# A change to a kernel

A Trainium2 kernel in raw Bass. Each change is traced through the code before it is run; then its result is given, and at the end why.

## The inputs

From the reference program:

~~~python
kernel_name = 'mk_xattn_ffn_d1_seqx_r4_8832a4'
~~~

The reference program's inputs, by name, type and shape:

~~~text
x: float32 [16, 128, 256]
ctx_1024: float32 [16, 128, 256]
L0_xattn_w_q: float32 [256, 256]
L0_xattn_b_q: float32 [256]
L0_xattn_w_k: float32 [256, 256]
L0_xattn_b_k: float32 [256]
L0_xattn_w_v: float32 [256, 256]
L0_xattn_b_v: float32 [256]
L0_xattn_w_o: float32 [256, 256]
L0_xattn_b_o: float32 [256]
L0_ffn_W_fc: float32 [1024, 256]
L0_ffn_W_proj: float32 [256, 1024]
~~~

## The kernel

This version passes the check below. Parts that the changes do not touch are left out, as marked.

~~~python
import concourse.bass as bass
from concourse import mybir
from contextlib import ExitStack
def layout():
    batches, seq, model, heads, ffn = 16, 128, 256, 16, 1024
    return batches, seq, model, heads, model // heads, ffn
def xattn_ffn_program(nc, x, ctx_t, wq_t, wk_t, wv_t, wo_t, wfc_t, wproj_t, qk_bias, b_v, b_o, out):
    F32, F32R = mybir.dt.float32, mybir.dt.float32r
    BF16, F16, I32 = mybir.dt.bfloat16, mybir.dt.float16, mybir.dt.int32
    ALU = mybir.AluOpType
    ACT = mybir.ActivationFunctionType
    AX = mybir.AxisListType
    B, S, D, H, DH, F = layout()
    P = 128
    GB = 4
    G = B // GB
    GT = GB * S
    C = D // P
    FC = F // P
    HC = H // C
    HQ = 4
    NQ = H // HQ
    PARTS = 3
    Q_ROWS = [0, 0, 0, 1, 1, 2]
    K_ROWS = [0, 1, 2, 0, 1, 0]
    ROWS = len(Q_ROWS) * DH
    ROWS_M = ROWS + PARTS
    VW = PARTS * DH + 1
    STEPS, BETA, THRESHOLD = 5, 0.9, 1.0
    EPS = 1e-5
    SCALE = DH ** -0.5
    GQ = GB * NQ
    T_STATS1, T_NORM1, T_XT = -21, -20, -19
    T_QK = [-17, -16, -14, -13]
    T_CTX, T_V = -15, [-12, -10]
    T_S1, T_MSPLIT, T_MT = -8, -5, -4
    T_XB = -8
    T_OEV, T_OT, T_OP = 5, 6, 7
    T_STATS2, T_NORM2, T_XT2 = 20, 21, 23
    T_G, T_H, T_Y = 25, 27, 41
    T_LIF, T_SPT = [[42, 43, 44, 45, 46], [42, 43, 45, 47, 49]], [47, 52]
    QUARTERS = range(T_STATS1, (G - 1) * GQ + T_SPT[-1] + 1)
    def at(u, start, step, count):
        i, rest = divmod(u - start, step)
        return i if rest == 0 and 0 <= i < count else None
    def group_at(u, start):
        return at(u, start, GQ, G)
    ctx = ExitStack()
    with ctx:
        def sb(name, shape, dt):
            return ctx.enter_context(nc.sbuf_tensor(name, shape, dt))
        def pb(name, shape, dt):
            return ctx.enter_context(nc.psum_tensor(name, shape, dt))
        def sem(name):
            return ctx.enter_context(nc.semaphore(name))
        X = sb("X", [P, B, D], F32)
        xn = sb("xn", [P, GB, D], F32)
# ... lines 58 to 62 left out
        Q = sb("Q", [P, 2, H, GT], BF16)
        K = sb("K", [P, 2, H, GT], BF16)
        V = sb("V", [P, 2, GB, H, VW], BF16)
# ... lines 66 to 70 left out
        prob = sb("prob", [P, 2, HQ * S], F32)
        prob_hi, prob_lo = prob[:, :, :].bitcast(BF16)[:, :, 1::2], prob[:, :, :].bitcast(F16)[:, :, 0::2]
# ... lines 73 to 78 left out
        h_f32 = sb("h_f32", [P, GT], F32)
        h_hi = sb("h_hi", [P, 2, GT], F32R)
        h_lo = sb("h_lo", [P, 2, GT], F32R)
        y_in = sb("y_in", [P, C, GT], F32)
        neg_mem = sb("neg_mem", [P, C, GT], F32)
        fired_now = sb("fired_now", [P, C, GT], BF16)
        spikes = sb("spikes", [P, C, GT], BF16)
        w_sizes = [("q", C, D), ("k", C, D), ("v", C, D), ("o", C, D), ("fc", C, F), ("proj", FC, D)]
        W_hi = {n: sb(f"w_{n}_hi", [P, c, w], F32R) for n, c, w in w_sizes}
        W_lo = {n: sb(f"w_{n}_lo", [P, c, w], F32R) for n, c, w in w_sizes}
        room = {"q": Q, "k": Q, "v": Q, "o": Q, "fc": Q, "proj": K}
        place = {"q": 0, "k": 512, "v": 1024, "o": 1536, "fc": 2048, "proj": 0}
        W_raw = {}
        for n, c, w in w_sizes:
            flat = room[n][:, 1, :, :].rearrange("p h t -> p (h t)").bitcast(F32)
            W_raw[n] = flat[:, place[n]:place[n] + c * w].rearrange("p (c w) -> p c w", c=c)
# ... lines 95 to 97 left out
        ident = sb("ident", [P, P], F32)
        ident_bf = sb("ident_bf", [P, P], BF16)
        stats = sb("stats", [P, GB, 6], F32)
        mean_var = sb("mean_var", [P, GB, 2], F32)
        stats2 = sb("stats2", [P, GB, 6], F32)
        mean_var2 = sb("mean_var2", [P, GB, 2], F32)
        var_eps = sb("var_eps", [P, 2, GB], F32)
        guess = sb("guess", [P, 2, GB], I32)
        rstd = sb("rstd", [P, 2, GB], F32)
# ... lines 107 to 112 left out
        p_y = [pb(f"p_y{m}", [P, GT], F32) for m in range(C)]
# ... lines 114 to 121 left out
        w_lo_done = {n: sem(f"w_lo_{n}") for n, _, _ in w_sizes}
        ident_step, ident_done, ones_done = sem("ident_step"), sem("ident_done"), sem("ones_done")
        dve_step, pool_step, act_step = sem("dve_step"), sem("pool_step"), sem("act_step")
        rstd1_done, rstd2_done = sem("rstd1_done"), sem("rstd2_done")
        xn_done, xn2_done = sem("xn_done"), sem("xn2_done")
        xt_done, xt_hi, xt_lo = sem("xt_done"), sem("xt_hi"), sem("xt_lo")
        ctx_hi, ctx_lo = sem("ctx_hi"), sem("ctx_lo")
        qk_done, qk_a, qk_r, qk_b, qk_c = (sem(n) for n in ("qk_done", "qk_a", "qk_r", "qk_b", "qk_c"))
        stacked = [sem("stacked0"), sem("stacked1")]
        v_done, v_r, v_a, v_r2, v_b, v_c = (sem(n) for n in ("v_done", "v_r", "v_a", "v_r2", "v_b", "v_c"))
        s_done, max_done, msplit_done = sem("s_done"), sem("max_done"), sem("msplit_done")
        mt_done, mcopy_done, mrow_in = sem("mt_done"), sem("mcopy_done"), sem("mrow_in")
        st_done, exp_done, plo_done, pv_done = sem("st_done"), sem("exp_done"), sem("plo_done"), sem("pv_done")
        att_done, ot_done, ot_hi, ot_lo = sem("att_done"), sem("ot_done"), sem("ot_hi"), sem("ot_lo")
        o_done, xb_done, x1_done = sem("o_done"), sem("xb_done"), sem("x1_done")
        xt2_done, xt2_hi, xt2_lo = sem("xt2_done"), sem("xt2_hi"), sem("xt2_lo")
        g_done, h_hi_done, h_lo_done, h_done = sem("g_done"), sem("h_hi_done"), sem("h_lo_done"), sem("h_done")
        y_done, spt_done, fin_done = sem("y_done"), sem("spt_done"), sem("fin_done")
        spk_done = [sem("spk_done0"), sem("spk_done1")]
        out_done = sem("out_done")
        block = ctx.enter_context(nc.Block())
        @block.sync
        def _(sp):
            def load_x(g):
                sp.dma_start(X[:, GB * g:GB * (g + 1), :],
                             x[GB * g:GB * (g + 1), :, :].rearrange("b s d -> s b d")).then_inc(x_in[g], 16)
            def load_w(n, w):
                sp.dma_start(W_raw[n], w.rearrange("(c p) w -> p c w", p=P)).then_inc(w_in[n], 16)
            def load_ctx(g):
                if g:
                    sp.wait_ge(ctx_hi, g)
                    sp.wait_ge(ctx_lo, g)
                sp.dma_start(ctx_raw[:, :, :], ctx_t[:, GT * g:GT * (g + 1)].rearrange("(c p) t -> p c t", p=P))\
                    .then_inc(ctx_in, 16)
            load_x(0)
            load_w("q", wq_t)
            load_ctx(0)
            load_w("k", wk_t)
            sp.dma_start(bias_qk[:, :], qk_bias).then_inc(bias_in, 16)
            load_w("v", wv_t)
            sp.dma_start(bias_v[:, :], b_v.partition_broadcast(P)).then_inc(bias_in, 16)
            sp.dma_start(bias_o[:, :], b_o.partition_broadcast(P)).then_inc(bias_in, 16)
            load_w("o", wo_t)
            load_w("fc", wfc_t)
            load_w("proj", wproj_t)
            for g in range(1, G):
                load_x(g)
            for u in QUARTERS:
                for i, start in enumerate(T_QK):
                    g = group_at(u, start)
                    if g is None:
                        continue
                    c = 2 * C * g + i
                    m = i % C
                    dst, rows = (Q, Q_ROWS) if i < C else (K, K_ROWS)
                    if g == 1 and i == 0:
                        for n, _, _ in w_sizes:
                            sp.wait_ge(w_hi_done[n], 1)
                            sp.wait_ge(w_lo_done[n], 1)
                    if g >= 2 and i == 0:
                        sp.wait_ge(st_done, GQ * (g - 1))
                    for part, ready in enumerate((qk_a, qk_b, qk_c)):
                        sp.wait_ge(ready, c + 1)
                        for r, p in enumerate(rows):
                            if p == part:
                                sp.dma_start(dst[DH * r:DH * (r + 1), g % 2, HC * m:HC * (m + 1), :],
                                             parts[:, c % 2, part, :]).then_inc(stacked[c % 2], 16)
                g = group_at(u, T_CTX)
                if g is not None and g + 1 < G:
                    load_ctx(g + 1)
                for m in range(C):
                    g = group_at(u, T_SPT[m])
                    if g is not None:
                        sp.wait_ge(fin_done, C * g + m + 1)
                        sp.dma_start(out[GB * g:GB * (g + 1), :, P * m:P * (m + 1)].rearrange("b s d -> s b d"),
                                     X[:, GB * g:GB * (g + 1), P * m:P * (m + 1)]).then_inc(out_done, 16)
            sp.wait_ge(out_done, 16 * C * G)
        @block.gpsimd
        def _(pool):
            steps = [0]
            def step(ins):
                steps[0] += 1
                ins.then_inc(pool_step, 1)
                pool.wait_ge(pool_step, steps[0])
            def split_lo(n):
                pool.wait_ge(w_hi_done[n], 1)
                nc.gpsimd.tensor_tensor(W_lo[n][:, :, :], W_raw[n], W_hi[n][:, :, :].bitcast(F32),
                                        ALU.subtract).then_inc(w_lo_done[n], 1)
            def membrane(g, t):
                m = 1
                n, y, fired, s = neg_mem[:, m, :], y_in[:, m, :], fired_now[:, m, :], spikes[:, m, :]
                if t == 0:
                    pool.wait_ge(y_done, C * g + m + 1)
                    step(nc.gpsimd.tensor_scalar(n, y, -1.0, None, ALU.mult))
                    step(nc.gpsimd.tensor_scalar(fired, n, -THRESHOLD, None, ALU.is_lt))
                    if g:
                        pool.wait_ge(spt_done, C * g)
                    step(nc.gpsimd.tensor_scalar(s, n, -THRESHOLD, None, ALU.is_lt))
                    return
                step(nc.gpsimd.tensor_scalar(n, n, BETA, None, ALU.mult))
                step(nc.gpsimd.tensor_tensor(n, n, y, ALU.subtract))
                step(nc.gpsimd.tensor_tensor(n, n, fired, ALU.add))
                step(nc.gpsimd.tensor_scalar(fired, n, -THRESHOLD, None, ALU.is_lt))
                last = nc.gpsimd.tensor_tensor(s, s, fired, ALU.add)
                if t == STEPS - 1:
                    last.then_inc(spk_done[m], 1)
                else:
                    step(last)
            step(nc.gpsimd.memset(ident[:, :], 0.0))
            nc.gpsimd.affine_select(out=ident[:, :], in_=ident[:, :], compare_op=ALU.not_equal, fill=1.0,
                                    base=0, pattern=[[-1, P]], channel_multiplier=1).then_inc(ident_done, 1)
            for u in QUARTERS:
                n = at(u, T_MSPLIT, NQ, B)
                if n is not None:
                    pool.wait_ge(max_done, NQ * (n + 1))
                    if n:
                        pool.wait_ge(mt_done, n)
                    m = row_max[:, n % 2, :]
                    step(nc.gpsimd.tensor_scalar(m_rest[:, :], m, -1.0, None, ALU.mult))
                    step(nc.gpsimd.tensor_scalar(m_parts[:, 0, :], m_rest[:, :], 1.0, None, ALU.mult))
                    step(nc.gpsimd.tensor_tensor(m_rest[:, :], m_rest[:, :], m_parts[:, 0, :], ALU.subtract))
                    step(nc.gpsimd.tensor_scalar(m_parts[:, 1, :], m_rest[:, :], 1.0, None, ALU.mult))
                    nc.gpsimd.tensor_tensor(m_parts[:, 2, :], m_rest[:, :], m_parts[:, 1, :],
                                            ALU.subtract).then_inc(msplit_done, 1)
                g = group_at(u, T_NORM1)
                if g is not None:
                    pool.wait_ge(rstd1_done, g + 1)
                    if g:
                        pool.wait_ge(xt_done, C * g)
                    if g >= 3:
                        pool.wait_ge(xt2_done, C * (g - 2))
                    for k in range(GB):
                        nc.gpsimd.tensor_scalar(xn[:, k, :], X[:, GB * g + k, :], mean_var[:, k, 0:1],
                                                rstd[:, 0, k:k + 1], ALU.subtract, ALU.mult).then_inc(xn_done, 1)
                g = group_at(u, T_NORM2)
                if g is not None:
                    pool.wait_ge(rstd2_done, g + 1)
                    if g:
                        pool.wait_ge(xt2_done, C * g)
                    pool.wait_ge(xt_done, C * min(g + 3, G))
                    for k in range(GB):
                        nc.gpsimd.tensor_scalar(xn[:, k, :], X[:, GB * g + k, :], mean_var2[:, k, 0:1],
                                                rstd[:, 1, k:k + 1], ALU.subtract, ALU.mult).then_inc(xn2_done, 1)
                for i, start in enumerate(T_QK):
                    g = group_at(u, start + 1)
                    if g is not None:
                        c = 2 * C * g + i
                        pool.wait_ge(qk_b, c + 1)
                        nc.gpsimd.tensor_tensor(parts[:, c % 2, 2, :], qk_rest[:, c % 2, :],
                                                parts[:, c % 2, 1, :], ALU.subtract).then_inc(qk_c, 1)
                g = group_at(u, T_CTX)
                if g is not None:
                    pool.wait_ge(ctx_hi, g + 1)
                    nc.gpsimd.tensor_tensor(op_lo[:, :, :], ctx_raw[:, :, :], op_hi[:, :, :].bitcast(F32),
                                            ALU.subtract).then_inc(ctx_lo, 1)
                for v in range(2):
                    g = group_at(u, T_V[v] + 1)
# ... lines 279 to 287 left out
                    if g is not None:
# ... lines 289 to 291 left out
                        for k in range(2):
                            pool.wait_ge(v_b, 2 * i + k + 1)
                            nc.gpsimd.tensor_tensor(dst[:, k, :, 2 * DH + 1:VW], rest[:, k],
                                                    dst[:, k, :, DH + 1:2 * DH + 1],
                                                    ALU.subtract).then_inc(v_c, 1)
                g = group_at(u, T_XB)
                if g is not None:
                    if g == 0:
                        pool.wait_ge(bias_in, 48)
                    pool.wait_ge(xn_done, GB * (g + 1))
                    for k in range(GB):
                        nc.gpsimd.tensor_tensor(X[:, GB * g + k, :], X[:, GB * g + k, :], bias_o[:, :],
                                                ALU.add).then_inc(xb_done, 1)
                if u == T_S1:
                    split_lo("fc")
                    split_lo("proj")
                for t in range(STEPS):
                    g = group_at(u, T_LIF[1][t])
                    if g is not None:
                        membrane(g, t)
        @block.scalar
        def _(act):
            steps = [0]
            def step(ins):
                steps[0] += 1
                ins.then_inc(act_step, 1)
                act.wait_ge(act_step, steps[0])
            def copy(dst, src):
                return nc.scalar.activation(dst, src, ACT.Copy)
            for u in QUARTERS:
# ... lines 322 to 372 left out
                for v in range(2):
# ... lines 374 to 383 left out
                    if g is not None:
                        i = 2 * g + v
                        for k in range(2):
                            act.wait_ge(v_r2, 2 * i + k + 1)
                            copy(V[:, g % 2, 2 * v + k, :, DH + 1:2 * DH + 1], rest[:, k]).then_inc(v_b, 1)
                if u == T_S1 - 1:
                    for n in ("fc", "proj"):
                        act.wait_ge(w_in[n], 16)
                        copy(W_hi[n][:, :, :], W_raw[n]).then_inc(w_hi_done[n], 1)
                for j in range(FC):
                    g = group_at(u, T_G + 2 * j)
                    if g is not None:
                        i = FC * g + j
                        act.wait_ge(g_done, i + 1)
                        if i:
                            act.wait_ge(h_lo_done, i)
                        step(nc.scalar.activation(h_f32[:, :], p_g[:, :], ACT.Relu))
                        step(nc.scalar.activation(h_f32[:, :], h_f32[:, :], ACT.Square))
                        if i >= 2:
                            act.wait_ge(h_done, i - 1)
                        copy(h_hi[:, i % 2, :], h_f32[:, :]).then_inc(h_hi_done, 1)
                for c in range(C):
                    g = group_at(u, T_XT2 + c)
                    if g is not None:
                        act.wait_ge(xt2_done, C * g + c + 1)
                        if g:
                            act.wait_ge(g_done, FC * g)
                        copy(x2_hi[:, c, :], p_t[:, :]).then_inc(xt2_hi, 1)
                g = group_at(u, T_Y)
                if g is not None:
                    act.wait_ge(h_done, FC * (g + 1))
                    for m in range(C):
                        if g:
                            act.wait_ge(spk_done[m], g)
                        copy(y_in[:, m, :], p_y[m][:, :]).then_inc(y_done, 1)
        @block.vector
        def _(dve):
            steps = [0]
            def step(ins):
                steps[0] += 1
                ins.then_inc(dve_step, 1)
                dve.wait_ge(dve_step, steps[0])
            def inverse_deviation(k, mv, done):
                step(nc.vector.tensor_scalar(var_eps[:, k, :], mv[:, :, 1], EPS, None, ALU.add))
                step(nc.vector.tensor_scalar(guess[:, k, :], var_eps[:, k, :].bitcast(I32), 1, None,
                                             ALU.logical_shift_right))
                step(nc.vector.tensor_scalar(guess[:, k, :], guess[:, k, :], -1, 0x5f3759df,
                                             ALU.mult, ALU.add))
                y, t, v = rstd[:, k, :], newton[:, k, :], var_eps[:, k, :]
                for i in range(3):
                    a = y if i else guess[:, k, :].bitcast(F32)
                    step(nc.vector.tensor_tensor(t, a, a, ALU.mult))
                    step(nc.vector.scalar_tensor_tensor(out=t, in0=t, scalar=-0.5, in1=v,
                                                        op0=ALU.mult, op1=ALU.mult))
                    last = nc.vector.scalar_tensor_tensor(out=y, in0=t, scalar=1.5, in1=a,
                                                          op0=ALU.add, op1=ALU.mult)
                    if i < 2:
                        step(last)
                last.then_inc(done, 1)
            def split_w(n):
                dve.wait_ge(w_in[n], 16)
                nc.vector.tensor_copy(W_hi[n][:, :, :], W_raw[n]).then_inc(w_hi_done[n], 1)
                dve.wait_ge(w_hi_done[n], 1)
                nc.vector.tensor_tensor(W_lo[n][:, :, :], W_raw[n], W_hi[n][:, :, :].bitcast(F32),
                                        ALU.subtract).then_inc(w_lo_done[n], 1)
            def membrane(g, t):
                m = 0
                n, y, fired, s = neg_mem[:, m, :], y_in[:, m, :], fired_now[:, m, :], spikes[:, m, :]
                if t == 0:
                    dve.wait_ge(y_done, C * g + m + 1)
                    step(nc.vector.tensor_scalar(n, y, -1.0, None, ALU.mult))
                    step(nc.vector.tensor_scalar(fired, n, -THRESHOLD, None, ALU.is_lt))
                    if g:
                        dve.wait_ge(spt_done, C * (g - 1) + m + 1)
                    step(nc.vector.tensor_copy(s, fired))
                    return
                step(nc.vector.scalar_tensor_tensor(out=n, in0=n, scalar=BETA, in1=y,
                                                    op0=ALU.mult, op1=ALU.subtract))
                step(nc.vector.tensor_tensor(n, n, fired, ALU.add))
                step(nc.vector.tensor_scalar(fired, n, -THRESHOLD, None, ALU.is_lt))
                last = nc.vector.tensor_tensor(s, s, fired, ALU.add)
                if t == STEPS - 1:
                    last.then_inc(spk_done[m], 1)
                else:
                    step(last)
            nc.vector.memset(K[ROWS:ROWS_M, 0, :, :], 1.0).then_inc(ones_done, 1)
            nc.vector.memset(V[:, :, :, :, DH:DH + 1], 1.0).then_inc(ones_done, 1)
            dve.wait_ge(ident_done, 1)
            nc.vector.tensor_copy(ident_bf[:, :], ident[:, :]).then_inc(ones_done, 1)
            for u in QUARTERS:
                i = at(u, T_S1, 1, B * NQ)
                if i is not None:
# ... lines 476 to 479 left out
                    nc.vector.tensor_reduce(row_max[:, n % 2, HQ * q:HQ * (q + 1)], p_s[:, :, :],
                                            AX.X, ALU.max).then_inc(max_done, 1)
                i = at(u, 0, 1, B * NQ)
                if i is not None:
                    dve.wait_ge(exp_done, i + 1)
                    nc.vector.tensor_tensor(prob_lo[:, i % 2, :], prob[:, i % 2, :], prob_hi[:, i % 2, :],
                                            ALU.subtract).then_inc(plo_done, 1)
                n = at(u, T_OEV, NQ, B)
                if n is not None:
                    dve.wait_ge(pv_done, NQ * (n + 1))
                    step(nc.vector.reciprocal(inv_sum[:, :], p_ov[:, :, DH]))
                    if n:
# ... lines 492 to 496 left out
                if n is not None:
                    dve.wait_ge(ot_hi, n + 1)
                    nc.vector.tensor_tensor(att_lo[:, :, :], p_t[:, 0:D].rearrange("p (c s) -> p c s", c=C),
                                            att_hi[:, :, :].bitcast(F32), ALU.subtract).then_inc(ot_lo, 1)
                n = at(u, T_OP, NQ, B)
                if n is not None:
                    dve.wait_ge(o_done, n + 1)
                    dve.wait_ge(xb_done, n + 1)
                    nc.vector.tensor_tensor(X[:, n, :], p_mm[:, 0:D], X[:, n, :], ALU.add).then_inc(x1_done, 1)
                    dve.wait_ge(x1_done, n + 1)
                    step(nc.vector.bn_stats(stats2[:, n % GB, :], X[:, n, :]))
                g = group_at(u, T_STATS2)
                if g is not None:
                    if g:
                        dve.wait_ge(xn2_done, GB * g)
                    for k in range(GB):
                        step(nc.vector.bn_aggr(mean_var2[:, k, :], stats2[:, k, :]))
                    inverse_deviation(1, mean_var2, rstd2_done)
                for c in range(C):
                    g = group_at(u, T_XT + c)
                    if g is not None:
                        dve.wait_ge(xt_hi, C * g + c + 1)
                        nc.vector.tensor_tensor(op_lo[:, c, :], p_t[:, :], op_hi[:, c, :].bitcast(F32),
                                                ALU.subtract).then_inc(xt_lo, 1)
                for i, start in enumerate(T_QK):
                    g = group_at(u, start)
# ... lines 523 to 532 left out
                for v in range(2):
                    g = group_at(u, T_V[v])
                    if g is not None:
# ... lines 536 to 543 left out
                        nc.vector.tensor_tensor(v_rest, p_mm[:, :].rearrange("p (k d) -> p k d", k=2),
                                                bias_v[:, :].unsqueeze(1).to_broadcast([P, 2, D]),
                                                ALU.add).then_inc(v_r, 1)
                g = group_at(u, T_STATS1)
                if g is not None:
                    dve.wait_ge(x_in[g], 16)
                    if g:
                        dve.wait_ge(xn_done, GB * g)
                    for k in range(GB):
                        step(nc.vector.bn_stats(stats[:, k, :], X[:, GB * g + k, :]))
                    for k in range(GB):
                        step(nc.vector.bn_aggr(mean_var[:, k, :], stats[:, k, :]))
                    inverse_deviation(0, mean_var, rstd1_done)
                if u == T_STATS1:
                    for n in ("q", "k", "v"):
                        split_w(n)
                if u == T_S1:
                    split_w("o")
                    dve.wait_ge(w_lo_done["proj"], 1)
                    nc.vector.memset(K[ROWS:ROWS_M, 1, :, :], 1.0).then_inc(ones_done, 1)
                for j in range(FC):
                    g = group_at(u, T_G + 2 * j + 1)
                    if g is not None:
                        i = FC * g + j
                        dve.wait_ge(h_hi_done, i + 1)
                        nc.vector.tensor_tensor(h_lo[:, i % 2, :], h_f32[:, :], h_hi[:, i % 2, :].bitcast(F32),
                                                ALU.subtract).then_inc(h_lo_done, 1)
                for c in range(C):
                    g = group_at(u, T_XT2 + c)
                    if g is not None:
                        dve.wait_ge(xt2_hi, C * g + c + 1)
                        nc.vector.tensor_tensor(x2_lo[:, c, :], p_t[:, :], x2_hi[:, c, :].bitcast(F32),
                                                ALU.subtract).then_inc(xt2_lo, 1)
                for t in range(STEPS):
                    g = group_at(u, T_LIF[0][t])
                    if g is not None:
                        membrane(g, t)
                for m in range(C):
                    g = group_at(u, T_SPT[m])
                    if g is not None:
                        dve.wait_ge(spt_done, C * g + m + 1)
                        res = X[:, GB * g:GB * (g + 1), P * m:P * (m + 1)]
                        nc.vector.scalar_tensor_tensor(
                            out=res, in0=p_t_bf[:, 0:GB * P].rearrange("p (k d) -> p k d", k=GB),
                            scalar=1.0 / STEPS, in1=res, op0=ALU.mult, op1=ALU.add).then_inc(fin_done, 1)
        @block.tensor
        def _(pe):
            t_reader, mm_reader = [], []
            def free(reader):
                if reader:
                    pe.wait_ge(*reader)
            def product(dst, w, wc, x_hi, x_lo, first, last):
                nc.tensor.matmul(dst, w[0], x_hi, start=first, stop=False)
                nc.tensor.matmul(dst, w[0], x_lo, start=False, stop=False)
                return nc.tensor.matmul(dst, w[1], x_hi, start=False, stop=last)
            for u in QUARTERS:
                i = at(u, 0, 1, B * NQ)
                if i is not None:
# ... lines 602 to 607 left out
                    for h in range(HQ):
                        last = nc.tensor.matmul(p_st[:, S * h:S * (h + 1)],
                                                K[0:ROWS_M, g % 2, HQ * q + h, S * k:S * (k + 1)],
                                                Q[0:ROWS_M, g % 2, HQ * q + h, S * k:S * (k + 1)],
                                                start=True, stop=True)
                    last.then_inc(st_done, 1)
                i = at(u, T_S1, 1, B * NQ)
                if i is not None:
                    n, q = divmod(i, NQ)
                    g, k = divmod(n, GB)
                    if q == 0 and k == 0:
                        for s in stacked:
                            pe.wait_ge(s, 16 * len(Q_ROWS) * C * (g + 1))
                        if g < 2:
                            pe.wait_ge(ones_done, 3 + g)
                    if i:
                        pe.wait_ge(max_done, i)
                    for h in range(HQ):
                        last = nc.tensor.matmul(p_s[:, h, :],
# ... lines 627 to 631 left out
                if i is not None:
                    n, q = divmod(i, NQ)
                    g, k = divmod(n, GB)
                    if q == 0 and n:
                        pe.wait_ge(att_done, n)
                    if q == 0 and k == 0:
                        pe.wait_ge(v_c, GB * (g + 1))
                    pe.wait_ge(plo_done, i + 1)
                    for j in range(HQ):
                        h = HQ * q + j
                        p_hi = prob_hi[:, i % 2, S * j:S * (j + 1)]
# ... lines 643 to 649 left out
                        last = nc.tensor.matmul(full, p_lo, v[:, 0:DH + 1], start=False, stop=True)
                    last.then_inc(pv_done, 1)
                n = at(u, T_MT, NQ, B)
                if n is not None:
                    pe.wait_ge(msplit_done, n + 1)
                    free(t_reader)
                    nc.tensor.transpose(p_t_bf[0:PARTS * H, 0:S], m_parts[:, :, :].rearrange("p a h -> p (a h)"),
                                        ident_bf[:, :]).then_inc(mt_done, 1)
                    t_reader = (mcopy_done, n + 1)
                n = at(u, T_OT, NQ, B)
                if n is not None:
                    pe.wait_ge(att_done, n + 1)
                    free(t_reader)
                    for c in range(C):
# ... lines 664 to 705 left out
                for v in range(2):
                    g = group_at(u, T_V[v])
                    if g is not None:
                        if g == 0 and v == 0:
                            pe.wait_ge(w_lo_done["v"], 1)
                        free(mm_reader)
                        for k in range(2):
# ... lines 713 to 717 left out
                        last.then_inc(v_done, 1)
                        mm_reader = (v_r, 2 * g + v + 1)
                for j in range(FC):
                    g = group_at(u, T_G + 2 * j)
                    if g is not None:
                        i = FC * g + j
                        if i == 0:
                            pe.wait_ge(w_lo_done["fc"], 1)
                        if j == 0:
                            pe.wait_ge(xt2_lo, C * (g + 1))
                        if i:
                            pe.wait_ge(h_hi_done, i)
                        for c in range(C):
                            cols = slice(P * j, P * (j + 1))
                            last = product(p_g[:, :], (W_hi["fc"][:, c, cols], W_lo["fc"][:, c, cols]), c,
                                           x2_hi[:, c, :], x2_lo[:, c, :], c == 0, c == C - 1)
                        last.then_inc(g_done, 1)
                for j in range(FC):
                    g = group_at(u, T_H + 2 * j)
                    if g is not None:
                        i = FC * g + j
                        if i == 0:
                            pe.wait_ge(w_lo_done["proj"], 1)
                        if j == 0 and g:
                            pe.wait_ge(y_done, C * g)
                        pe.wait_ge(h_lo_done, i + 1)
                        for m in range(C):
                            cols = slice(P * m, P * (m + 1))
# ... lines 746 to 748 left out
                for c in range(C):
                    g = group_at(u, T_XT2 + c)
                    if g is not None:
                        if c == 0:
                            pe.wait_ge(xn2_done, GB * (g + 1))
                        free(t_reader)
                        for k in range(GB):
# ... lines 756 to 759 left out
                for m in range(C):
                    g = group_at(u, T_SPT[m])
                    if g is not None:
                        pe.wait_ge(spk_done[m], g + 1)
                        free(t_reader)
                        for k in range(GB):
                            last = nc.tensor.transpose(p_t_bf[:, S * k:S * (k + 1)],
                                                       spikes[:, m, S * k:S * (k + 1)], ident_bf[:, :])
                        last.then_inc(spt_done, 1)
                        t_reader = (fin_done, C * g + m + 1)
def kernel(**inputs):
    import numpy as np
    import concourse.bacc as bacc
    from concourse.bass_utils import run_bass_kernel_spmd
    B, S, D, H, DH, F = layout()
    C = D // 128
    a = {n: np.asarray(v) for n, v in inputs.items()}
    def by_dim(w):
        return w.reshape(C, H // C, DH, -1).transpose(0, 2, 1, 3).reshape(D, -1)
    b_q = by_dim(a["L0_xattn_b_q"][:, None]).reshape(C, 128)
    b_k = by_dim(a["L0_xattn_b_k"][:, None]).reshape(C, 128)
    arrays = {
        "x": a["x"],
        "ctx_t": a["ctx_1024"].reshape(B * S, D).T,
        "wq_t": by_dim(a["L0_xattn_w_q"]).T,
        "wk_t": by_dim(a["L0_xattn_w_k"]).T,
        "wv_t": a["L0_xattn_w_v"].T,
        "wo_t": a["L0_xattn_w_o"].T,
        "wfc_t": a["L0_ffn_W_fc"].T,
        "wproj_t": a["L0_ffn_W_proj"].T,
        "qk_bias": np.concatenate([b_q, b_k]).T,
        "b_v": a["L0_xattn_b_v"],
        "b_o": a["L0_xattn_b_o"],
    }
    arrays = {n: np.ascontiguousarray(v) for n, v in arrays.items()}
    nc = bacc.Bacc("TRN2", target_bir_lowering=False, num_devices=1)
    args = [nc.dram_tensor(n, v.shape, mybir.dt.from_np(v.dtype), kind="ExternalInput").ap()
            for n, v in arrays.items()]
    out = nc.dram_tensor("out", (B, S, D), mybir.dt.float32, kind="ExternalOutput").ap()
    xattn_ffn_program(nc, *args, out)
    r = run_bass_kernel_spmd(nc, [arrays], core_ids=[0])
    return r.results[0]["out"]
~~~

## The check

Each version is built for the chip and then run in the instruction-level simulator with its race detector on. The run must end, and the outputs must be finite and agree with the reference within bounds. A version can fail by a data race, a semaphore race, a deadlock, NaN or inf, wrong values, a read of memory that it has not written, or a refusal by the build. The simulator fills memory that was never written with NaN and refuses most reads of bytes that still belong to an earlier tile. The race detector takes semaphore waits and drains, with what follows from them, as order. Queue order serves between TensorE's matmuls and transposes, except in the row-tile case below; on another engine it does not order a compute instruction's write after an earlier compute instruction's read, whatever the distance. It also counts as data races, when nothing orders them, two engines on one PSUM bank and 32-partition quadrant, reads included; two matmuls from different row tiles of one tiling mode into one bank and quadrant; and two Pool instructions in which different Q7 cores both read or both write the same 16 partitions, the cores being counted from each operand's start partition. A wait on an engine's compute instruction covers its earlier compute instructions. Most reads of SBUF or PSUM bytes last written under another tensor's name are refused, padding included.

## Change 1, to the kernel above

~~~diff
--- before.py
+++ after.py
@@ -1,4 +1,5 @@
 import concourse.bass as bass
+import numpy as np
 from concourse import mybir
 from contextlib import ExitStack
 def layout():
@@ -30,16 +31,18 @@
     EPS = 1e-5
     SCALE = DH ** -0.5
     GQ = GB * NQ
-    T_STATS1, T_NORM1, T_XT = -21, -20, -19
+    T_NORM1, T_XT = -20, -19
     T_QK = [-17, -16, -14, -13]
     T_CTX, T_V = -15, [-12, -10]
     T_S1, T_MSPLIT, T_MT = -8, -5, -4
     T_XB = -8
-    T_OEV, T_OT, T_OP = 5, 6, 7
-    T_STATS2, T_NORM2, T_XT2 = 20, 21, 23
-    T_G, T_H, T_Y = 25, 27, 41
-    T_LIF, T_SPT = [[42, 43, 44, 45, 46], [42, 43, 45, 47, 49]], [47, 52]
-    QUARTERS = range(T_STATS1, (G - 1) * GQ + T_SPT[-1] + 1)
+    T_OEV, T_OT, T_OP = 4, 5, 6
+    T_NORM2, T_XT2 = 18, 19
+    T_G = [21, 22, 24, 25, 27, 28, 30, 31]
+    T_H = [23, 24, 26, 27, 29, 30, 32, 33]
+    T_Y = 33
+    T_LIF, T_SPT = [[34, 36, 38, 40, 42], [35, 37, 39, 41, 43]], [43, 44]
+    QUARTERS = range(T_NORM1, (G - 1) * GQ + T_SPT[-1] + 1)
     def at(u, start, step, count):
         i, rest = divmod(u - start, step)
         return i if rest == 0 and 0 <= i < count else None
@@ -88,6 +91,8 @@
         W_lo = {n: sb(f"w_{n}_lo", [P, c, w], F32R) for n, c, w in w_sizes}
         room = {"q": Q, "k": Q, "v": Q, "o": Q, "fc": Q, "proj": K}
         place = {"q": 0, "k": 512, "v": 1024, "o": 1536, "fc": 2048, "proj": 0}
+        K_ones = K[ROWS:ROWS_M, :, :, :].rearrange("p g h t -> p g (h t)").bitcast(F32)
+        TWO_ONES = float(np.array([0x3f803f80], np.uint32).view(np.float32)[0])
         W_raw = {}
         for n, c, w in w_sizes:
             flat = room[n][:, 1, :, :].rearrange("p h t -> p (h t)").bitcast(F32)
@@ -122,7 +127,6 @@
         w_lo_done = {n: sem(f"w_lo_{n}") for n, _, _ in w_sizes}
         ident_step, ident_done, ones_done = sem("ident_step"), sem("ident_done"), sem("ones_done")
         dve_step, pool_step, act_step = sem("dve_step"), sem("pool_step"), sem("act_step")
-        rstd1_done, rstd2_done = sem("rstd1_done"), sem("rstd2_done")
         xn_done, xn2_done = sem("xn_done"), sem("xn2_done")
         xt_done, xt_hi, xt_lo = sem("xt_done"), sem("xt_hi"), sem("xt_lo")
         ctx_hi, ctx_lo = sem("ctx_hi"), sem("ctx_lo")
@@ -131,7 +135,8 @@
         v_done, v_r, v_a, v_r2, v_b, v_c = (sem(n) for n in ("v_done", "v_r", "v_a", "v_r2", "v_b", "v_c"))
         s_done, max_done, msplit_done = sem("s_done"), sem("max_done"), sem("msplit_done")
         mt_done, mcopy_done, mrow_in = sem("mt_done"), sem("mcopy_done"), sem("mrow_in")
-        st_done, exp_done, plo_done, pv_done = sem("st_done"), sem("exp_done"), sem("plo_done"), sem("pv_done")
+        st_done, exp_done, plo_done, plo_pool_done, pv_done = (
+            sem(n) for n in ("st_done", "exp_done", "plo_done", "plo_pool_done", "pv_done"))
         att_done, ot_done, ot_hi, ot_lo = sem("att_done"), sem("ot_done"), sem("ot_hi"), sem("ot_lo")
         o_done, xb_done, x1_done = sem("o_done"), sem("xb_done"), sem("x1_done")
         xt2_done, xt2_hi, xt2_lo = sem("xt2_done"), sem("xt2_hi"), sem("xt2_lo")
@@ -207,30 +212,20 @@
                 pool.wait_ge(w_hi_done[n], 1)
                 nc.gpsimd.tensor_tensor(W_lo[n][:, :, :], W_raw[n], W_hi[n][:, :, :].bitcast(F32),
                                         ALU.subtract).then_inc(w_lo_done[n], 1)
-            def membrane(g, t):
-                m = 1
-                n, y, fired, s = neg_mem[:, m, :], y_in[:, m, :], fired_now[:, m, :], spikes[:, m, :]
-                if t == 0:
-                    pool.wait_ge(y_done, C * g + m + 1)
-                    step(nc.gpsimd.tensor_scalar(n, y, -1.0, None, ALU.mult))
-                    step(nc.gpsimd.tensor_scalar(fired, n, -THRESHOLD, None, ALU.is_lt))
-                    if g:
-                        pool.wait_ge(spt_done, C * g)
-                    step(nc.gpsimd.tensor_scalar(s, n, -THRESHOLD, None, ALU.is_lt))
-                    return
-                step(nc.gpsimd.tensor_scalar(n, n, BETA, None, ALU.mult))
-                step(nc.gpsimd.tensor_tensor(n, n, y, ALU.subtract))
-                step(nc.gpsimd.tensor_tensor(n, n, fired, ALU.add))
-                step(nc.gpsimd.tensor_scalar(fired, n, -THRESHOLD, None, ALU.is_lt))
-                last = nc.gpsimd.tensor_tensor(s, s, fired, ALU.add)
-                if t == STEPS - 1:
-                    last.then_inc(spk_done[m], 1)
-                else:
-                    step(last)
             step(nc.gpsimd.memset(ident[:, :], 0.0))
             nc.gpsimd.affine_select(out=ident[:, :], in_=ident[:, :], compare_op=ALU.not_equal, fill=1.0,
                                     base=0, pattern=[[-1, P]], channel_multiplier=1).then_inc(ident_done, 1)
+            pool.wait_ge(ident_done, 1)
+            nc.gpsimd.memset(K_ones[:, 0, :], TWO_ONES).then_inc(ones_done, 1)
+            pool.wait_ge(ones_done, 1)
+            nc.gpsimd.memset(V[:, :, :, :, DH:DH + 1], 1.0).then_inc(ones_done, 1)
+            pool.wait_ge(ones_done, 2)
             for u in QUARTERS:
+                i = at(u, 0, 1, B * NQ)
+                if i is not None and i % NQ == NQ - 1:
+                    pool.wait_ge(exp_done, i + 1)
+                    nc.gpsimd.tensor_tensor(prob_lo[:, i % 2, :], prob[:, i % 2, :], prob_hi[:, i % 2, :],
+                                            ALU.subtract).then_inc(plo_pool_done, 1)
                 n = at(u, T_MSPLIT, NQ, B)
                 if n is not None:
                     pool.wait_ge(max_done, NQ * (n + 1))
@@ -243,25 +238,6 @@
                     step(nc.gpsimd.tensor_scalar(m_parts[:, 1, :], m_rest[:, :], 1.0, None, ALU.mult))
                     nc.gpsimd.tensor_tensor(m_parts[:, 2, :], m_rest[:, :], m_parts[:, 1, :],
                                             ALU.subtract).then_inc(msplit_done, 1)
-                g = group_at(u, T_NORM1)
-                if g is not None:
-                    pool.wait_ge(rstd1_done, g + 1)
-                    if g:
-                        pool.wait_ge(xt_done, C * g)
-                    if g >= 3:
-                        pool.wait_ge(xt2_done, C * (g - 2))
-                    for k in range(GB):
-                        nc.gpsimd.tensor_scalar(xn[:, k, :], X[:, GB * g + k, :], mean_var[:, k, 0:1],
-                                                rstd[:, 0, k:k + 1], ALU.subtract, ALU.mult).then_inc(xn_done, 1)
-                g = group_at(u, T_NORM2)
-                if g is not None:
-                    pool.wait_ge(rstd2_done, g + 1)
-                    if g:
-                        pool.wait_ge(xt2_done, C * g)
-                    pool.wait_ge(xt_done, C * min(g + 3, G))
-                    for k in range(GB):
-                        nc.gpsimd.tensor_scalar(xn[:, k, :], X[:, GB * g + k, :], mean_var2[:, k, 0:1],
-                                                rstd[:, 1, k:k + 1], ALU.subtract, ALU.mult).then_inc(xn2_done, 1)
                 for i, start in enumerate(T_QK):
                     g = group_at(u, start + 1)
                     if g is not None:
@@ -305,10 +281,15 @@
                 if u == T_S1:
                     split_lo("fc")
                     split_lo("proj")
-                for t in range(STEPS):
-                    g = group_at(u, T_LIF[1][t])
-                    if g is not None:
-                        membrane(g, t)
+                    pool.wait_ge(w_lo_done["proj"], 1)
+                    nc.gpsimd.memset(K_ones[:, 1, :], TWO_ONES).then_inc(ones_done, 1)
+                for j in range(FC):
+                    g = group_at(u, T_G[j] + 1)
+                    if g is not None:
+                        i = FC * g + j
+                        pool.wait_ge(h_hi_done, i + 1)
+                        nc.gpsimd.tensor_tensor(h_lo[:, i % 2, :], h_f32[:, :], h_hi[:, i % 2, :].bitcast(F32),
+                                                ALU.subtract).then_inc(h_lo_done, 1)
         @block.scalar
         def _(act):
             steps = [0]
@@ -391,7 +372,7 @@
                         act.wait_ge(w_in[n], 16)
                         copy(W_hi[n][:, :, :], W_raw[n]).then_inc(w_hi_done[n], 1)
                 for j in range(FC):
-                    g = group_at(u, T_G + 2 * j)
+                    g = group_at(u, T_G[j])
                     if g is not None:
                         i = FC * g + j
                         act.wait_ge(g_done, i + 1)
@@ -416,6 +397,7 @@
                         if g:
                             act.wait_ge(spk_done[m], g)
                         copy(y_in[:, m, :], p_y[m][:, :]).then_inc(y_done, 1)
+                        nc.scalar.activation(neg_mem[:, m, :], p_y[m][:, :], ACT.Copy, scale=-1.0).then_inc(y_done, 1)
         @block.vector
         def _(dve):
             steps = [0]
@@ -423,7 +405,7 @@
                 steps[0] += 1
                 ins.then_inc(dve_step, 1)
                 dve.wait_ge(dve_step, steps[0])
-            def inverse_deviation(k, mv, done):
+            def inverse_deviation(k, mv):
                 step(nc.vector.tensor_scalar(var_eps[:, k, :], mv[:, :, 1], EPS, None, ALU.add))
                 step(nc.vector.tensor_scalar(guess[:, k, :], var_eps[:, k, :].bitcast(I32), 1, None,
                                              ALU.logical_shift_right))
@@ -437,21 +419,17 @@
                                                         op0=ALU.mult, op1=ALU.mult))
                     last = nc.vector.scalar_tensor_tensor(out=y, in0=t, scalar=1.5, in1=a,
                                                           op0=ALU.add, op1=ALU.mult)
-                    if i < 2:
-                        step(last)
-                last.then_inc(done, 1)
+                    step(last)
             def split_w(n):
                 dve.wait_ge(w_in[n], 16)
                 nc.vector.tensor_copy(W_hi[n][:, :, :], W_raw[n]).then_inc(w_hi_done[n], 1)
                 dve.wait_ge(w_hi_done[n], 1)
                 nc.vector.tensor_tensor(W_lo[n][:, :, :], W_raw[n], W_hi[n][:, :, :].bitcast(F32),
                                         ALU.subtract).then_inc(w_lo_done[n], 1)
-            def membrane(g, t):
-                m = 0
+            def membrane(g, m, t):
                 n, y, fired, s = neg_mem[:, m, :], y_in[:, m, :], fired_now[:, m, :], spikes[:, m, :]
                 if t == 0:
-                    dve.wait_ge(y_done, C * g + m + 1)
-                    step(nc.vector.tensor_scalar(n, y, -1.0, None, ALU.mult))
+                    dve.wait_ge(y_done, 2 * (C * g + m + 1))
                     step(nc.vector.tensor_scalar(fired, n, -THRESHOLD, None, ALU.is_lt))
                     if g:
                         dve.wait_ge(spt_done, C * (g - 1) + m + 1)
@@ -466,10 +444,8 @@
                     last.then_inc(spk_done[m], 1)
                 else:
                     step(last)
-            nc.vector.memset(K[ROWS:ROWS_M, 0, :, :], 1.0).then_inc(ones_done, 1)
-            nc.vector.memset(V[:, :, :, :, DH:DH + 1], 1.0).then_inc(ones_done, 1)
             dve.wait_ge(ident_done, 1)
-            nc.vector.tensor_copy(ident_bf[:, :], ident[:, :]).then_inc(ones_done, 1)
+            nc.vector.tensor_copy(ident_bf[:, :], ident[:, :]).then_inc(ident_done, 1)
             for u in QUARTERS:
                 i = at(u, T_S1, 1, B * NQ)
                 if i is not None:
@@ -480,7 +456,7 @@
                     nc.vector.tensor_reduce(row_max[:, n % 2, HQ * q:HQ * (q + 1)], p_s[:, :, :],
                                             AX.X, ALU.max).then_inc(max_done, 1)
                 i = at(u, 0, 1, B * NQ)
-                if i is not None:
+                if i is not None and i % NQ < NQ - 1:
                     dve.wait_ge(exp_done, i + 1)
                     nc.vector.tensor_tensor(prob_lo[:, i % 2, :], prob[:, i % 2, :], prob_hi[:, i % 2, :],
                                             ALU.subtract).then_inc(plo_done, 1)
@@ -505,13 +481,17 @@
                     nc.vector.tensor_tensor(X[:, n, :], p_mm[:, 0:D], X[:, n, :], ALU.add).then_inc(x1_done, 1)
                     dve.wait_ge(x1_done, n + 1)
                     step(nc.vector.bn_stats(stats2[:, n % GB, :], X[:, n, :]))
-                g = group_at(u, T_STATS2)
+                g = group_at(u, T_NORM2)
                 if g is not None:
-                    if g:
-                        dve.wait_ge(xn2_done, GB * g)
                     for k in range(GB):
                         step(nc.vector.bn_aggr(mean_var2[:, k, :], stats2[:, k, :]))
-                    inverse_deviation(1, mean_var2, rstd2_done)
+                    inverse_deviation(1, mean_var2)
+                    if g:
+                        dve.wait_ge(xt2_done, C * g)
+                    dve.wait_ge(xt_done, C * min(g + 3, G))
+                    for k in range(GB):
+                        nc.vector.tensor_scalar(xn[:, k, :], X[:, GB * g + k, :], mean_var2[:, k, 0:1],
+                                                rstd[:, 1, k:k + 1], ALU.subtract, ALU.mult).then_inc(xn2_done, 1)
                 for c in range(C):
                     g = group_at(u, T_XT + c)
                     if g is not None:
@@ -544,40 +524,37 @@
                         nc.vector.tensor_tensor(v_rest, p_mm[:, :].rearrange("p (k d) -> p k d", k=2),
                                                 bias_v[:, :].unsqueeze(1).to_broadcast([P, 2, D]),
                                                 ALU.add).then_inc(v_r, 1)
-                g = group_at(u, T_STATS1)
+                g = group_at(u, T_NORM1)
                 if g is not None:
                     dve.wait_ge(x_in[g], 16)
-                    if g:
-                        dve.wait_ge(xn_done, GB * g)
                     for k in range(GB):
                         step(nc.vector.bn_stats(stats[:, k, :], X[:, GB * g + k, :]))
                     for k in range(GB):
                         step(nc.vector.bn_aggr(mean_var[:, k, :], stats[:, k, :]))
-                    inverse_deviation(0, mean_var, rstd1_done)
-                if u == T_STATS1:
+                    inverse_deviation(0, mean_var)
+                    if g:
+                        dve.wait_ge(xt_done, C * g)
+                    if g >= 3:
+                        dve.wait_ge(xt2_done, C * (g - 2))
+                    for k in range(GB):
+                        nc.vector.tensor_scalar(xn[:, k, :], X[:, GB * g + k, :], mean_var[:, k, 0:1],
+                                                rstd[:, 0, k:k + 1], ALU.subtract, ALU.mult).then_inc(xn_done, 1)
+                if u == T_NORM1:
                     for n in ("q", "k", "v"):
                         split_w(n)
                 if u == T_S1:
                     split_w("o")
-                    dve.wait_ge(w_lo_done["proj"], 1)
-                    nc.vector.memset(K[ROWS:ROWS_M, 1, :, :], 1.0).then_inc(ones_done, 1)
-                for j in range(FC):
-                    g = group_at(u, T_G + 2 * j + 1)
-                    if g is not None:
-                        i = FC * g + j
-                        dve.wait_ge(h_hi_done, i + 1)
-                        nc.vector.tensor_tensor(h_lo[:, i % 2, :], h_f32[:, :], h_hi[:, i % 2, :].bitcast(F32),
-                                                ALU.subtract).then_inc(h_lo_done, 1)
                 for c in range(C):
                     g = group_at(u, T_XT2 + c)
                     if g is not None:
                         dve.wait_ge(xt2_hi, C * g + c + 1)
                         nc.vector.tensor_tensor(x2_lo[:, c, :], p_t[:, :], x2_hi[:, c, :].bitcast(F32),
                                                 ALU.subtract).then_inc(xt2_lo, 1)
-                for t in range(STEPS):
-                    g = group_at(u, T_LIF[0][t])
-                    if g is not None:
-                        membrane(g, t)
+                for m in range(C):
+                    for t in range(STEPS):
+                        g = group_at(u, T_LIF[m][t])
+                        if g is not None:
+                            membrane(g, m, t)
                 for m in range(C):
                     g = group_at(u, T_SPT[m])
                     if g is not None:
@@ -619,7 +596,7 @@
                         for s in stacked:
                             pe.wait_ge(s, 16 * len(Q_ROWS) * C * (g + 1))
                         if g < 2:
-                            pe.wait_ge(ones_done, 3 + g)
+                            pe.wait_ge(ones_done, 2 + g)
                     if i:
                         pe.wait_ge(max_done, i)
                     for h in range(HQ):
@@ -636,7 +613,10 @@
                         pe.wait_ge(att_done, n)
                     if q == 0 and k == 0:
                         pe.wait_ge(v_c, GB * (g + 1))
-                    pe.wait_ge(plo_done, i + 1)
+                    if q < NQ - 1:
+                        pe.wait_ge(plo_done, (NQ - 1) * n + q + 1)
+                    else:
+                        pe.wait_ge(plo_pool_done, n + 1)
                     for j in range(HQ):
                         h = HQ * q + j
                         p_hi = prob_hi[:, i % 2, S * j:S * (j + 1)]
@@ -651,6 +631,8 @@
                     last.then_inc(pv_done, 1)
                 n = at(u, T_MT, NQ, B)
                 if n is not None:
+                    if n == 0:
+                        pe.wait_ge(ident_done, 2)
                     pe.wait_ge(msplit_done, n + 1)
                     free(t_reader)
                     nc.tensor.transpose(p_t_bf[0:PARTS * H, 0:S], m_parts[:, :, :].rearrange("p a h -> p (a h)"),
@@ -718,7 +700,7 @@
                         last.then_inc(v_done, 1)
                         mm_reader = (v_r, 2 * g + v + 1)
                 for j in range(FC):
-                    g = group_at(u, T_G + 2 * j)
+                    g = group_at(u, T_G[j])
                     if g is not None:
                         i = FC * g + j
                         if i == 0:
@@ -733,13 +715,13 @@
                                            x2_hi[:, c, :], x2_lo[:, c, :], c == 0, c == C - 1)
                         last.then_inc(g_done, 1)
                 for j in range(FC):
-                    g = group_at(u, T_H + 2 * j)
+                    g = group_at(u, T_H[j])
                     if g is not None:
                         i = FC * g + j
                         if i == 0:
                             pe.wait_ge(w_lo_done["proj"], 1)
                         if j == 0 and g:
-                            pe.wait_ge(y_done, C * g)
+                            pe.wait_ge(y_done, 2 * C * g)
                         pe.wait_ge(h_lo_done, i + 1)
                         for m in range(C):
                             cols = slice(P * m, P * (m + 1))
@@ -768,7 +750,6 @@
                         last.then_inc(spt_done, 1)
                         t_reader = (fin_done, C * g + m + 1)
 def kernel(**inputs):
-    import numpy as np
     import concourse.bacc as bacc
     from concourse.bass_utils import run_bass_kernel_spmd
     B, S, D, H, DH, F = layout()
~~~

### Trace

1. Hunks in order.
- numpy import moves to the top; the last hunk drops the inner one.
- Schedule: T_STATS1/2 go; T_OEV, T_OT, T_OP = 4, 5, 6; T_NORM2 = 18, T_XT2 = 19; T_G and T_H become lists; T_Y = 33; T_LIF and T_SPT are earlier; QUARTERS starts at -20.
- `K_ones` is an F32 view of K rows 96 to 98; TWO_ONES is two bf16 1.0 values.
- rstd1_done and rstd2_done go; plo_pool_done is added.
- Pool loses membrane and both norms. It gains the K and V memsets (ones_done), prob_lo for q = 3, the slot 1 K memset and h_lo.
- ACT: T_G[j]; a second read of p_y into neg_mem, so y_done counts 2 per m.
- DVE: inverse_deviation is fully stepped; membrane runs for both m; the ident_bf copy increments ident_done; prob_lo only for q < 3; both norms.
- PE: ones_done 2 + g, split plo waits, `ident_done, 2`, T_G[j], T_H[j], y_done 2·C·g.

2. ident_done. Pool's affine_select gives 1; DVE waits for 1, and its copy gives 2. Pool now also waits `ident_done, 1`. Can different increments meet that wait? DVE's increment follows its own wait on Pool's, so value 1 always comes from affine_select. PE waits for 2 at the first T_MT (u = -4), before its first printed use of ident_bf. Every increment is ordered.

3. ones_done. All three increments are now Pool's, with waits for 1 and 2 between them. The third comes at u = -8, after `w_lo_done["proj"]`, when W_raw["proj"] in K slot 1 has been read by ACT (w_hi_done) and Pool. PE for g = 0 waits for 2 and for g = 1 waits for 3, which matches. K_ones has shape [3, 2, 4096] F32 from partition 96, with an element-aligned start and K's name. The Trainium skill (GPSIMD Engine Reference) lists memset for that engine, and the operand is in SBUF.

4. Pool core rule. The K memset starts at partition 96, so core 0 by count writes partitions that other Pool instructions give to core 6. Its predecessor is closed by `pool.wait_ge(ident_done, 1)` and its successor by `ones_done, 1`. At u = -8 the memset of slot 1 is preceded by the wait on w_lo_done["proj"], which covers all earlier Pool instructions. What follows it? Pool waits on nothing of its own after it. At u = -7 there is no Pool work in the printed lines: T_V[v] + 1 is -11 and -9. The next instruction is at u = -5, `step(tensor_scalar(m_rest, m, ...))`, which writes all 128 partitions, 96 to 111 included, by core 6.

5. Does `pool.wait_ge(max_done, 4)` order that write after the memset? max_done follows PE's p_s matmuls for i = 0 to 3, which waited for ones_done 2 only. The DVE instructions before the reduces wait on x_in, w_in["o"], v_done and the like. In the base, DVE waited for w_lo_done["proj"]; that line is removed, and it would precede the memset in any case. ACT does not wait on ones_done in the printed lines. The first wait for 3 is PE's at u = 8. So the memset (core 0, partitions 96 to 98) and the m_rest write (core 6, partitions 96 to 111) are unordered, and both write. The stated rule counts two Pool instructions in which different cores both write the same 16 partitions, and it does not ask for the same bytes. The careful waits around the first memset fit that reading. This is a data race on every schedule, at u = -5. A Pool instruction in left-out lines 279 to 291 could alter the neighbour, but those lines are not printed.

6. prob_lo on Pool. The output is a strided F16 view of prob's low halves, with in0 `prob` and in1 prob_hi, all in SBUF from partition 0. Pool handles i = 3, 7, ..., 63 in slot 1 after exp_done i + 1. PE waits: i = 0 needs plo_done 1, i = 2 needs 3, i = 3 needs plo_pool_done 1, i = 4 needs 4, i = 62 needs 48, i = 63 needs plo_pool_done 16. The counts agree. ACT's wait before it overwrites a prob slot lies in lines 322 to 372, which are left out. Whether Pool accepts the mixed dtypes, the Trainium skill does not say.

7. Norms on DVE, and the waits removed. NORM1(g) is at u = 16g - 20, NORM2(g) at 16g + 18, so the xn order is N1(0), N1(1), N1(2), N2(0) at 18, N1(3) at 28, N2(1) at 34. N2(0) waits xt_done 6, reached by PE at u = 13 and 14. N1(3) waits xt2_done 2, from u = 19 and 20. N2(1) waits xt_done 8, from u = 29 and 30. No wait points forward. The dropped `xn_done` and `xn2_done` waits protected mean_var and rstd against the norm's reads. Between N1(g) and the bn_aggr of N1(g+1), stepped bn_stats run, and a wait on a DVE instruction covers the earlier ones. For N2 the stepped reciprocal and bn_stats2 do the same. T_OP for n = 3 is at u = 18 and precedes N2(0) in the body, so stats2 is complete.

8. h pipeline. With i = 8g + j, ACT at T_G[j] waits h_lo_done i, then h_done i - 1. Take j = 2 at u = 24: ACT needs h_done 1 from PE's H(0) at u = 23. PE's order is G0 (21), G1 (22, needs h_hi 1), H0 (23, needs h_lo 1), G2 (24, needs h_hi 2), H1 (24), G3 (25, needs h_hi 3). ACT j = 3 needs h_done 2 from H1 at 24. Pool's h_lo(j) sits at T_G[j] + 1, and h_lo(1) at 23 precedes its use at 24. For j = 7: G at 31, h_lo at 32, H at 33. ACT's T_Y block at 33 waits h_done 8, and PE's H7 at 33 needs no later ACT work; the left-out PE blocks at that quarter cannot be checked. The h_lo slot overwrite follows h_hi_done i + 1, which follows h_done i - 1. The next group's G0 is at 37 and its H0 at 39 waits y_done 4. The chain closes.

9. neg_mem. ACT writes it after `spk_done[m], g`, incremented on DVE's last membrane instruction, which covers its reads. DVE waits y_done 2(2g + m + 1): 2, 4, then 14 and 16. PE waits 4g before it rewrites p_y, which covers both reads. Membrane m = 1 starts at 35 and waits spt_done 2g, given at u = 44 - 16 = 28 relative. At u = 43 DVE runs m = 1, t = 4, then the T_SPT[0] block; spk_done[0] was raised at 42. spk_done[1] at 43 serves PE at 44. The values are unchanged.

10. p_t users. The order is kept through `t_reader`. OT falls at 4n + 5 and MT at 4n - 4; XT2 at 19 and 20 meets MT at 20, SPT at 43 and 44 meets MT at 44. The readers' waits are partly in left-out lines; the printed DVE order shows no cycle.

11. Weighing. The counts, values and waits of steps 2, 3 and 6 to 10 close as far as printed. A build refusal of Pool's F16 or F32R outputs is possible, though `split_lo` already writes F32R on Pool. The unordered pair of step 5, the partition-96 memset against the full-width m_rest write, follows from printed lines on every schedule and comes early. The forecast is a data race.

Verdict before the run: it fails with a data race (chance of passing: 35 in 100).

### Result

The version failed with a data race.

~~~text
RaceCondition: Serialization hazard (Pool instruction with Q7 core 0 writing SBUF partitions 96-111 then Pool instruction with Q7 core 6 writing SBUF partitions 96-111): the earlier instruction is Pool instruction #29 and engine Pool is only synchronized with Pool instructions through #28 when the current instruction issues; two Q7 cores both reading, or both writing, the same 16 SBUF partitions at the same time can corrupt data and hang the Pool engine (seen on trn2 hardware). Make the Pool engine wait for the earlier instruction's completion before it issues the current one.
Earlier instruction:
I-299 :  PL Memset wait:S[w_lo_proj]>=1 out=[dt.float32@K_set+790528:[[8192, 3], [1, 4096]]] mode=Const constant=1065369472  update:S[ones_done]++1
Current instruction:
I-301 :  PL TensorScalarPtr wait:S[max_done]>=4 out=[dt.float32@m_rest_set:[[16, 128], [1, 16]]] in=[dt.float32@row_max_set:[[32, 128], [1, 16]], -1] op0=AluOpType.mult reverse0=False op1=AluOpType.bypass reverse1=False apply_transpose=False is_tensor_scalar_addr=False is_scalar_tensor_tensor=False is_tensor_tensor_scan=False negate_second_output=False  update:S[pool_step]++1
~~~

## Trying a fix

Steps 4 and 5 found this fault. Pool instruction #29 is the slot 1 memset of `K_ones`, core 0 on partitions 96-111; the `m_rest` write has core 6 there, and `max_done` at 4 leaves Pool synchronized only through #28. Pool must wait for `ones_done` at 3, directly after that memset.

~~~diff
--- before.py
+++ after.py
@@ -284,4 +284,5 @@
                     pool.wait_ge(w_lo_done["proj"], 1)
                     nc.gpsimd.memset(K_ones[:, 1, :], TWO_ONES).then_inc(ones_done, 1)
+                    pool.wait_ge(ones_done, 3)
                 for j in range(FC):
                     g = group_at(u, T_G[j] + 1)
~~~

All three increments of `ones_done` are Pool's and come in order, so the value 3 means that the slot 1 memset has completed. The wait names an increment already issued, so it cannot deadlock, and it precedes every later Pool instruction. The two earlier memsets are already closed. What remains is a second fault behind the first, in the new schedule, the Pool `prob_lo` or the left-out waits; the printed counts agree, so a pass is likely. Chance of passing: 77 in 100.

The patched version passed the check.

The run confirms the missing wait: with it the version passes, though it was not run on a chip. The patch cures the fault and keeps the whole change. It gives up only overlap between the memset and Pool's later work. "Directly after that memset" is too strict: the wait for 3 would also serve just before the first `m_rest` step at `T_MSPLIT`. The printed lines show no second place to mend.

## Why change 1 failed

The deciding rule comes from the check: two Pool instructions that no wait or drain orders, and in which different cores both write the same 16 partitions, race, even on different tensors, because the cores are counted from each operand's start partition. In the kernel above VectorE filled these rows, so the rule did not apply to them.

The message says that such an overlap can corrupt data and hang Pool on trn2. The Trainium skill, GPSIMD Engine Reference, agrees that consecutive Pool instructions are no barrier between cores. No chip run was made.

The trace in hindsight. The forecast was right, and steps 4 and 5 decided it. Step 4's claim that the next Pool instruction is at u = -5 holds at u = -8 too, because the `T_XB` block precedes the memset in the body. In step 9 the `y_done` counts 2 and 4 are those of g = 0, and 14 and 16 those of g = 3. Step 5's doubt about left-out lines is settled: I-301 is the unordered neighbour. Step 6's doubt about mixed dtypes on Pool and step 10's left-out waits are settled for the check by the patched version, which keeps those lines.

To carry over. When an instruction whose operand starts at a partition other than 0 moves to GpSimd, compare it with the Pool instructions before and after it. Where a different core by count writes the same 16 partitions in both, or reads them in both, a wait, directly or through another engine, or an explicit drain must order the two, whatever tensors they touch.
